# A change to a kernel

A Trainium2 kernel in raw Bass. Each change is traced through the code before it is run; then its result is given, and at the end why.

## The inputs

From the reference program:

~~~python
kernel_name = 'mk_vit_tower_d1_tok_img256_r4_03af98'
~~~

The reference program's inputs, by name, type and shape:

~~~text
x: float32 [4, 1, 1024, 64]
L0_tok_d_gamma_batched: float32 [1024, 1024]
L0_tok_Wq: float32 [64, 64]
L0_tok_bq: float32 [64]
L0_tok_Wk: float32 [64, 64]
L0_tok_bk: float32 [64]
L0_tok_Wv: float32 [64, 64]
L0_tok_bv: float32 [64]
L0_tok_Wo: float32 [64, 64]
L0_tok_bo: float32 [64]
L0_tok_prelu_a: float32 []
L0_attn_qkv_w: float32 [64, 192]
L0_attn_qkv_b: float32 [192]
L0_attn_proj_w: float32 [64, 64]
L0_attn_proj_b: float32 [64]
L0_attn_rpb_table: float32 [127, 8]
L0_ffn_gamma: float32 [64]
L0_ffn_beta: float32 [64]
L0_ffn_Wr: float32 [64, 8]
L0_ffn_br: float32 [8]
L0_ffn_W1: float32 [8, 64, 128]
L0_ffn_b1: float32 [8, 128]
L0_ffn_W2: float32 [8, 128, 64]
L0_ffn_b2: float32 [8, 64]
~~~

## The kernel

This version passes the check below. Parts that the changes do not touch are left out, as marked.

~~~python
import numpy as np
import concourse.bass as bass
from concourse import mybir
from contextlib import ExitStack
def vit_tower_kernel(nc, x_t, gamma_t, tok_pack, aug_pack, wide_pack, b2_rows, rpb_rev, out):
    fp32 = mybir.dt.float32
    bf16 = mybir.dt.bfloat16
    ALU = mybir.AluOpType
    ACT = mybir.ActivationFunctionType
    AX = mybir.AxisListType.X
    P = 128
    D, N_ALL = x_t.shape
    T = gamma_t.shape[0]
    B = N_ALL // T
    NT = T // P
    HALF = T // 2
    NH, RPB = rpb_rev.shape
    DH = D // NH
    G = B * NH
    PARTS = 3
    E = b2_rows.shape[0] // PARTS
# ... lines 22 to 24 left out
    VC = 32
    FW = 2 * P
    CH = 512
    NCH = N_ALL // CH
    KX = 96
# ... lines 30 to 35 stand in the diff
    f_scratch = nc.dram_tensor("bias_parts", [G, PARTS, FW], bf16).ap()
    out_v = out.rearrange("(n p) d -> p n d", p=P)
    ctx = ExitStack()
    with ctx:
        def sb(name, shape, dt):
            return ctx.enter_context(nc.sbuf_tensor(name, shape, dt))
        def sem(name):
            return ctx.enter_context(nc.semaphore(name))
        gamma_sb = sb("gamma_sb", [P, NT, T], fp32)
        x_all = sb("x_all", [KX, N_ALL], fp32)
        tok_w = sb("tok_w", [D, tok_pack.shape[1]], fp32)
# ... lines 47 to 64 stand in the diff
        b2_rest = sb("b2_rest", [PARTS * E, D], fp32)
        b2_p = sb("b2_p", [P, PARTS, D], bf16)
        rpb_s = sb("rpb_s", [NH, RPB], fp32)
        f_diff = sb("f_diff", [NH, FW], fp32)
        f_rest = sb("f_rest", [NH, FW], fp32)
        f_p = sb("f_p", [NH, PARTS, FW], bf16)
        ident = sb("ident", [P, P], fp32)
        ident_b = sb("ident_b", [P, P], bf16)
# ... lines 73 to 75 left out
        rank = sb("rank", [P, B * NT, E], fp32)
# ... lines 77 to 89 left out
        h_all = sb("h_all", [P, B * NT, D], fp32)
        xc = sb("xc", [P, 2, NT, D], fp32)
        sq = sb("sq", [P, NT, D], fp32)
        hn = sb("hn", [P, 2, NT, D], fp32)
# ... lines 94 to 98 left out
        rstd = sb("rstd", [P, 2, NT], fp32)
        shrink = sb("shrink", [P, 2, 4, NT], fp32)
        vv_t = sb("vv_t", [P, HALF], fp32)
        hn_t = sb("hn_t", [D + 1, T], fp32)
# ... lines 103 to 111 left out
        probs = sb("probs", [P, 4, T], fp32)
        nmax = sb("nmax", [P, 2, NT], fp32)
        max_rest = sb("max_rest", [P, 2, NT], fp32)
        max_p = sb("max_p", [P, 2, PARTS, NT], bf16)
        max_t = sb("max_t", [PARTS * NT, P], bf16)
# ... lines 117 to 123 stand in the diff
        hot1 = sb("hot1", [P, B * NT, E], fp32)
        hot2 = sb("hot2", [P, B * NT, E], fp32)
        top1 = sb("top1", [P, B * NT], fp32)
        top2 = sb("top2", [P, B * NT], fp32)
        rk = sb("rk", [P, B * NT], fp32)
        gap = sb("gap", [P, B * NT], fp32)
        e_gap = sb("e_gap", [P, B * NT], fp32)
        den = sb("den", [P, B * NT], fp32)
        w_top1 = sb("w_top1", [P, B * NT], fp32)
        w_top2 = sb("w_top2", [P, B * NT], fp32)
        w_full = sb("w_full", [P, B * NT, E], fp32)
        w_rest = sb("w_rest", [P, B * NT, E], fp32)
        w_p = sb("w_p", [P, B * NT, PARTS, E], bf16)
        xn_all = gamma_sb[0:D + 1, 0:N_ALL // T, :].rearrange("p b t -> p (b t)")
        wt_all = gamma_sb[:, NT // 2:NT // 2 + N_ALL // (2 * T), :].rearrange("p b t -> p (b t)").bitcast(bf16)
# ... lines 139 to 142 left out
        ps = ctx.enter_context(nc.psum_tensor("ps", [P, 8, 512], fp32))
        tok_w_loaded = sem("tok_w_loaded")
        wide_loaded = sem("wide_loaded")
        small_loaded = sem("small_loaded")
        aug_loaded = sem("aug_loaded")
# ... lines 148 to 176 left out
        xc_ready = sem("xc_ready")
        sq_ready = sem("sq_ready")
# ... lines 179 to 181 left out
        hn_ready = sem("hn_ready")
# ... lines 183 to 193 left out
        qk_stored = [sem(f"qk_stored{i}") for i in range(PARTS)]
# ... lines 195 to 199 left out
        s1_reduced = [sem(f"s1_reduced{i}") for i in range(2)]
# ... lines 201 to 205 left out
        exp_done = [sem(f"exp_done{i}") for i in range(2)]
        pv_done = [sem(f"pv_done{i}") for i in range(4)]
        o_copied = [sem(f"o_copied{u}") for u in range(RING)]
        o_turned = sem("o_turned")
        o_normed = sem("o_normed")
# ... lines 211 to 220 stand in the diff
        w_turned = sem("w_turned")
        w_t_copied = sem("w_t_copied")
        up_done = sem("up_done")
# ... lines 224 to 231 left out
        res_seq = sem("res_seq")
# ... lines 233 to 244 left out
        def _(sp):
            sp.dma_start(tok_w[:, :], tok_pack).then_inc(tok_w_loaded, 16)
            sp.dma_start(x_all[0:D, 0:T], x_t[:, 0:T]).then_inc(x_loaded[0], 16)
            gamma_v = gamma_t.rearrange("(s p) t -> p s t", p=P)
            sp.dma_start(gamma_sb[:, 0:2, :], gamma_v[:, 0:2, :]).then_inc(gamma_loaded[0], 16)
            sp.dma_start(wide_w[:, :], wide_pack).then_inc(wide_loaded, 16)
# ... lines 251 to 265 left out
            def load_head(g, u):
                rows = PARTS * DH
# ... lines 268 to 329 left out
        def _(pool):
# ... lines 331 to 336 left out
            def ones_where(m, base, pattern, mult):
                return gp.affine_select(out=m, in_=m, compare_op=ALU.not_equal, fill=1.0, base=base,
                                        pattern=pattern, channel_multiplier=mult)
            after(gp.memset(ident[:, :], 0.0))
            ones_where(ident[:, :], 0, [[-1, P]], 1).then_inc(ident_ready, 1)
            for m, value in ((f_diff[:, :], 0.0), (b2_p[:, :, :], 0.0), (q_ring[D:P, :, :], 0.0),
                             (k_ring[D:P, :, :], 0.0), (k_ring[MAXROW:MAXROW + PARTS, :, :], 1.0)):
# ... lines 344 to 350 stand in the diff
            for m in (ident_b[:, :], pair_sum[:, :], pick[:, :, :]):
                after(gp.memset(m, 0.0))
            after(ones_where(ident_b[:, :], 0, [[-1, P]], 1))
# ... lines 354 to 360 left out
            def power(n):
                par = n % 2
                pool.wait_ge(var_ready, n + 1)
                gp.tensor_tensor(varm[:, par, :], var[:, par, :], inv_d[:, :], ALU.mult).then_inc(vare_ready, 1)
                pool.wait_ge(vare_ready, n * 2 + 1)
                gp.tensor_tensor(vare[:, par, :], varm[:, par, :], eps_s[:, :], ALU.add).then_inc(vare_ready, 1)
                pool.wait_ge(vare_ready, n * 2 + 2)
# ... lines 368 to 374 stand in the diff
                    pool.wait_ge(s1_reduced[1], g * (NT // 2) + NT // 2)
                    pool.wait_ge(max_turned[v], g2 + 1)
                    k = g * 3
                    def step(n, ins):
                        ins.then_inc(max_seq, 1)
                        pool.wait_ge(max_seq, k + n)
                    p0, p1, p2 = (max_p[:, v, i, :] for i in range(PARTS))
                    step(1, gp.tensor_tensor(p0, nmax[:, v, :], zeros[:, :], ALU.add))
# ... lines 383 to 393 stand in the diff
                def then(ins):
                    step[0] += 1
# ... lines 396 to 403 left out
                gp.tensor_tensor(rstd[:, par, :], rstd[:, par, :], w[:, 3, :], ALU.mult).then_inc(rstd_ready, 1)
        @block.scalar
        def _(act):
            A = nc.scalar
            def square(n):
                act.wait_ge(xc_ready, n + 1)
                act.wait_ge(var_ready, n)
                A.activation(sq[:, :, :], xc[:, n % 2, :, :], ACT.Square).then_inc(sq_ready, 1)
            def flat(a, b, rows=P):
                return ps[0:rows, a:b, :].rearrange("p a n -> p (a n)")
            def leave_g(b):
# ... lines 415 to 417 left out
                A.activation(g_t[:, b % 2, :], flat(4, 6, KX), ACT.Copy).then_inc(g_copied, 1)
                act.wait_ge(vt_projected, b + 1)
                act.wait_ge(v_turned, b)
                A.activation(vt_s[:, :], ps[:, 6, :], ACT.Copy).then_inc(vt_copied, 1)
# ... lines 422 to 439 left out
            for b in range(B + 1):
                for u in range(2 * NT):
# ... lines 442 to 457 left out
                    if u == 12 and b > 0:
# ... lines 459 to 461 left out
                        A.activation(qk_h[:, :], flat(6, 8), ACT.Identity,
                                     scale=qk_scale[:, 0:1]).then_inc(qk_h_ready, 1)
# ... lines 464 to 479 left out
            def output_copy(g, u):
                act.wait_ge(pv_done[3], g * (NT // 4) + 1)
                act.wait_ge(o_turned, g - 1)
                A.activation(o_t[:, :], ps[:, PVB, 0:2 * P], ACT.Copy).then_inc(o_copied[(u - 1) % RING], 1)
            def attend_act(it, first, last):
                for u in range(RING):
                    g = it * RING + u
                    for s in range(NT):
                        for j in range(2):
# ... lines 489 to 491 left out
                            A.activation(probs[:, s % 4, HALF * j:HALF * (j + 1)], ps[:, S2A + j, :],
                                         ACT.Exp).then_inc(exp_done[j], 1)
# ... lines 494 to 497 left out
            attend_act(0, True, False)
            with act.Fori(1, G // RING - 1) as it:
# ... lines 500 to 525 stand in the diff
                act.wait_ge(ffn_done, n)
                A.activation(ye_t[:, :], ps[:, 6, :], ACT.Copy).then_inc(ye_copied, 1)
            def experts_act(c2, first):
                for i in range(2):
                    n = c2 * 2 + i
                    for e2 in range(E // 2):
                        act.wait_ge(up_done, n * (E // 2) + (e2 + 1))
                        if not (first and i == 0 and e2 < 2):
                            act.wait_ge(hid_scaled[(2 * e2 - 3) % 4], n * 2 + e2 // 2)
                        A.activation(hid[:, e2 % 2, :], flat(2 * (e2 % 2), 2 * (e2 % 2) + 2),
# ... lines 536 to 541 stand in the diff
            leave_ye(NCH - 1)
        @block.vector
        def _(dve):
# ... lines 545 to 547 left out
                def step(ins):
                    count[0] += 1
                    ins.then_inc(counter, 1)
                    dve.wait_ge(counter, base + count[0])
# ... lines 552 to 554 left out
            V.memset(x_all[D:KX, 0:T], 1.0).then_inc(x_ones, 1)
# ... lines 556 to 559 left out
            for b in range(1, B):
                V.memset(x_all[D:KX, T * b:T * (b + 1)], 1.0).then_inc(x_ones, 1)
            for e in range(E):
                V.memset(rank[:, :, e:e + 1], float(E - e))
            def small_tables():
# ... lines 565 to 569 left out
                step(V.tensor_tensor(f_rest[:, :], f_diff[:, :], f_p[:, 0, :], ALU.subtract))
                step(V.tensor_copy(f_p[:, 1, :], f_rest[:, :]))
                V.tensor_tensor(f_p[:, 2, :], f_rest[:, :], f_p[:, 1, :], ALU.subtract).then_inc(f_ready, 1)
                rows = slice(0, PARTS * E)
                step(V.tensor_copy(b2_p[rows, 0, :], b2_r[:, :]))
# ... lines 575 to 580 stand in the diff
                par = n % 2
                step = chain(norm_seq, 2 * n)
                step(V.tensor_reduce(mean[:, par, :], src, AX, ALU.add))
                step(V.tensor_scalar(nmean[:, par, :], mean[:, par, :], -1.0 / D, None, ALU.mult))
                V.tensor_tensor(xc[:, par, :, :], src, over_d(nmean[:, par, :]), ALU.add).then_inc(xc_ready, 1)
            def norm_var(n):
                dve.wait_ge(sq_ready, n + 1)
                V.tensor_reduce(var[:, n % 2, :], sq[:, :, :], AX, ALU.add).then_inc(var_ready, 1)
# ... lines 589 to 594 stand in the diff
                dve.wait_ge(s1_ready, g * NT + (s + 1))
                bank = S1A + 2 * (s % 2)
                V.tensor_reduce(nmax[:, par, s:s + 1], ps[:, bank:bank + 2, :].rearrange("p a n -> p (a n)"),
                                AX, ALU.max, negate=True).then_inc(s1_reduced[s % 2], 1)
            first = 0
            for b in range(B + 1):
                n = b - 1
                for u in range(2 * NT):
                    if b < B:
# ... lines 604 to 609 left out
                        V.tensor_tensor(gated[:, at % 4, :], ps[:, at % 3, :],
                                        gamma_sb[:, s, HALF * j:HALF * (j + 1)], ALU.mult).then_inc(tok_gated, 1)
# ... lines 612 to 619 left out
                    if u == 3:
                        dve.wait_ge(y_turned, b)
                        if n == 0:
                            dve.wait_ge(wide_loaded, 16)
                        bo_m = bo_b.rearrange("p (a b d) -> p a b d", a=1, b=1).to_broadcast([P, NT // 2, 2, D])
                        V.tensor_tensor(y_s[:, :, :].rearrange("p (j c) d -> p c j d", j=2),
                                        ps[:, 7, :].rearrange("p (c j d) -> p c j d", j=2, d=D), bo_m,
                                        ALU.add).then_inc(y_read, 1)
                        dve.wait_ge(y_read, b)
                        V.tensor_scalar(neg_s[:, :, :], y_s[:, :, :], 0.0, alpha, ALU.min, ALU.mult).then_inc(y_seq, 1)
                    if u == 4:
                        dve.wait_ge(y_seq, b)
                        V.scalar_tensor_tensor(out=h_n, in0=y_s[:, :, :], scalar=0.0, in1=neg_s[:, :, :],
                                               op0=ALU.max, op1=ALU.add).then_inc(h_ready, 1)
# ... lines 634 to 639 left out
                    if u == 13:
                        dve.wait_ge(qk_h_ready, b)
                        dve.wait_ge(qk_m_ready, n)
                        V.scalar_tensor_tensor(out=qk_rest[:, :], in0=ps[:, 6:8, :].rearrange("p a n -> p (a n)"),
                                               scalar=qk_scale[:, 0:1], in1=qk_h[:, :], op0=ALU.mult,
                                               op1=ALU.subtract).then_inc(qk_r_ready, 1)
                    if u == 14:
# ... lines 647 to 649 left out
                        V.tensor_tensor(qk_l[:, :], qk_rest[:, :], qk_m[:, :], ALU.subtract).then_inc(qk_l_ready, 1)
            def normalize(n):
                dve.wait_ge(o_turned, n + 1)
                o_v = ps[:, MISC, 0:2 * P].rearrange("p (c j x) -> p c j x", c=2, x=VC)
                rec_v = o_rec[:, :].rearrange("p (c j o) -> p c j o", c=2, o=1)
                V.reciprocal(rec_v, o_v[:, :, :, DH:DH + 1]).then_inc(rec_ready, 1)
                dve.wait_ge(rec_ready, n + 1)
# ... lines 657 to 662 stand in the diff
                    for s in range(NT):
                        if not (last and u >= RING - 2):
                            if s == 0:
                                dve.wait_ge(max_split, g + 1)
# ... lines 667 to 717 stand in the diff
                    dve.wait_ge(out_stored[i], stored)
                V.tensor_tensor(out_s[:, i, :, :], ps[:, 7, 0:CH // P * D].rearrange("p (m d) -> p m d", d=D),
                                h_all[:, ds(n * (CH // P), CH // P), :], ALU.add).then_inc(out_ready, 1)
            def experts_dve(c2, first):
                for i in range(2):
                    n = c2 * 2 + i
                    for e in range(E):
                        dve.wait_ge(hid_ready[(e // 2) % 2], n * 2 + (e // 4 + 1))
                        dve.wait_ge(spread_done, n * E + (e + 1))
                        if not (first and i == 0 and e < 4):
# ... lines 728 to 733 stand in the diff
            with dve.Fori(1, NCH // 2) as c2:
                experts_dve(c2, False)
            residual(NCH - 1, 1, 16 * (NCH // 2 - 1) + 1)
        @block.tensor
        def _(pe):
            mm = nc.tensor.matmul
            def turn_four(dst_bank, src, done):
                for c in range(NT // 2):
                    last = nc.tensor.transpose(ps[:, dst_bank, P * c:P * (c + 1)], src[:, P * c:P * (c + 1)],
                                               ident[:, :])
                last.then_inc(done, 1)
            def turn(src, bank, done):
                for m in range(NT):
                    c = m % (NT // 2)
                    last = nc.tensor.transpose(ps[0:D, bank + m // (NT // 2), P * c:P * (c + 1)], src(m), ident[:, :])
                last.then_inc(done, 1)
            pe.wait_ge(tok_w_loaded, 16)
            mm(ps[0:D + 1, 3, 0:D + 1], wq_t, wk_t, start=True, stop=True)
            mm(ps[0:D + 1, 3, P:P + D], wv_t, wo_s, start=True, stop=True).then_inc(folded, 1)
# ... lines 753 to 810 left out
            first = 0
# ... lines 812 to 869 left out
            def scores_by_key(g, s, u):
                for j in range(2):
                    pe.wait_ge(exp_done[j], g * NT + (s + 1))
# ... lines 873 to 880 left out
            def values(it, g, m, u):
                if m == 0 and not (isinstance(g, int) and g == 0):
                    pe.wait_ge(o_copied[(u - 1) % RING], it + (2 if u else 1))
                for j in range(2):
                    pe.wait_ge(exp_done[j], g * NT + (m + 2))
# ... lines 886 to 889 left out
            def turn_output(before, copied, maxima):
                pe.wait_ge(o_copied[before], copied)
                pe.wait_ge(max_copied, maxima)
# ... lines 893 to 898 stand in the diff
                    ahead = not (last and u >= RING - 2)
                    start, end = first and u == 0, last and u == RING - 1
# ... lines 901 to 905 left out
                    for s in range(NT):
# ... lines 907 to 915 left out
                        if s == 1 and not end:
                            if not (first and u < 2):
                                pe.wait_ge(o_normed, g - 1)
                            turn_maxima(g + 1, (u + 1) % 2)
                        if s == 4 and end:
# ... lines 921 to 926 stand in the diff
            attend_pe(G // RING - 1, False, True)
            for m in (NT - 2, NT - 1):
                values(G // RING - 1, G - 1, m, RING - 1)
# ... lines 930 to 964 stand in the diff
                   start=(e < 2), stop=(e >= E - 2)).then_inc(down_done[e % 4], 1)
            def finish(n, first):
                if not first:
# ... lines 968 to 975 left out
            def experts_pe(c2, first):
                for i in range(2):
                    n = c2 * 2 + i
                    start = first and i == 0
                    for e2 in range(E // 2):
                        if not (start and e2 < 2):
                            pe.wait_ge(hid_ready[e2 % 2], n * 2 + e2 // 2)
# ... lines 983 to 991 left out
                        for k in range(2):
                            if e2:
                                if e2 == 1 and k == 0 and not start:
                                    pe.wait_ge(ye_copied, n)
# ... lines 996 to 1002 stand in the diff
                experts_pe(c2, False)
            for k in range(2):
                down(NCH - 1, E - 2 + k)
            finish(NCH - 1, False)
def kernel(**inputs):
    import concourse.bacc as bacc
    from concourse.bass_utils import run_bass_kernel_spmd
    a = {k: np.asarray(v) for k, v in inputs.items()}
    x = a["x"]
    tok = lambda n: a["L0_tok_" + n]
    att = lambda n: a["L0_attn_" + n]
# ... lines 1014 to 1033 stand in the diff
    nc = bacc.Bacc("TRN2", target_bir_lowering=False, num_devices=1)
    feeds, args = {}, []
    for name, v in arrays.items():
        v = np.ascontiguousarray(v)
        feeds[name] = v
        args.append(nc.dram_tensor(name, v.shape, mybir.dt.from_np(v.dtype), kind="ExternalInput").ap())
# ... lines 1040 to 1043 left out
~~~

## The check

Each version is built for the chip and then run in the instruction-level simulator with its race detector on. The run must end, and the outputs must be finite and agree with the reference within bounds. A version can fail by a data race, a semaphore race, a deadlock, NaN or inf, wrong values, a read of memory that it has not written, or a refusal by the build. The simulator fills memory that was never written with NaN and refuses most reads of bytes that still belong to an earlier tile.

## Change 1, to the kernel above

~~~diff
--- before.py
+++ after.py
@@ -30,6 +30,7 @@
     EPS = 1e-5
     SCALE = float(DH) ** -0.5
     LOWEST = -3.0e38
+    RT = N_ALL // P // 2
     ds = bass.ds
     qk_scratch = nc.dram_tensor("qk_parts", [G, 2, PARTS, DH, T], bf16).ap()
     v_scratch = nc.dram_tensor("v_padded", [G, P, NT * VC], fp32).ap()
@@ -47,18 +48,19 @@
         A = D + 1
         wq_t, wk_t, wv_t = (tok_w[:, A * i:A * (i + 1)] for i in range(3))
         wo_s = tok_w[:, 3 * A:3 * A + D]
-        gam_c = tok_w[:, 3 * A + D:3 * A + D + 1]
-        bet_c = tok_w[:, 3 * A + D + 1:3 * A + D + 2]
         aug_w = sb("aug_w", [D + 1, aug_pack.shape[1]], fp32)
         qk_w = aug_w[:, 0:2 * D]
         vv_w = aug_w[:, 2 * D:3 * D]
-        proj_a = aug_w[:, 3 * D:4 * D]
-        wr_a = aug_w[:, 4 * D:4 * D + E]
-        w1_a = aug_w[:, 4 * D + E:].rearrange("p (e h) -> p e h", e=E)
+        wr_a = aug_w[:, 3 * D:3 * D + E]
+        w1_a = aug_w[:, 3 * D + E:].rearrange("p (e h) -> p e h", e=E)
         wide_w = sb("wide_w", [P, wide_pack.shape[1]], fp32)
         w2_s = wide_w[:, 0:E * D].rearrange("p (e d) -> p e d", e=E)
         bo_b = wide_w[:, E * D:E * D + D]
         alpha = wide_w[:, E * D + D:E * D + D + 1]
+        proj_s = wide_w[:, E * D + D + 1:E * D + 2 * D + 1]
+        proj_b, gam_c, bet_c = (wide_w[:, E * D + 2 * D + i:E * D + 2 * D + i + 1] for i in (1, 2, 3))
+        proj2 = sb("proj2", [P, P], fp32)
+        wr_pad = sb("wr_pad", [D + 1, VC], fp32)
         wqk = sb("wqk", [KX, KX], fp32)
         wvo = sb("wvo", [KX, D], fp32)
         b2_r = sb("b2_r", [PARTS * E, D], fp32)
@@ -117,7 +119,9 @@
         o_t = sb("o_t", [P, 2 * P], fp32)
         o_rec = sb("o_rec", [P, NT], fp32)
         attn = sb("attn", [P, NT, G * DH], fp32)
-        ao_t = sb("ao_t", [D + 1, 2, T], fp32)
+        ao_t = sb("ao_t", [P, HALF], fp32)
+        pt_s = sb("pt_s", [P, HALF], fp32)
+        lg_t = sb("lg_t", [P, HALF], fp32)
         lg = sb("lg", [P, B * NT, E], fp32)
         lg2 = sb("lg2", [P, B * NT, E], fp32)
         eq = sb("eq", [P, B * NT, E], fp32)
@@ -211,10 +215,16 @@
         wt_cleared = sem("wt_cleared")
         ao_turned = sem("ao_turned")
         ao_t_copied = sem("ao_t_copied")
+        weights_padded = sem("weights_padded")
         proj_done = sem("proj_done")
+        pt_copied = sem("pt_copied")
+        pt_turned = sem("pt_turned")
         xn_turned = sem("xn_turned")
         xn_ready = sem("xn_ready")
         routed = sem("routed")
+        lg_t_copied = sem("lg_t_copied")
+        lg_turned = sem("lg_turned")
+        lg_read = sem("lg_read")
         gap_ready = sem("gap_ready")
         e_gap_ready = sem("e_gap_ready")
         w_split = sem("w_split")
@@ -344,7 +354,7 @@
                 after(gp.memset(m, value))
             after(gp.memset(v_pad[:, :, :, :], 0.0))
             after(gp.memset(v_pad[:, :, :, DH:DH + 1], 1.0))
-            for m, value in ((hn_t[D:D + 1, :], 1.0), (ao_t[D:D + 1, :, :], 1.0)):
+            for m, value in ((hn_t[D:D + 1, :], 1.0), (proj2[:, :], 0.0), (wr_pad[:, :], 0.0)):
                 after(gp.memset(m, value))
             gp.memset(flip_b[:, :], 0.0).then_inc(pads_ready, 1)
             pool.wait_ge(pads_ready, 1)
@@ -368,7 +378,7 @@
                 return gp.tensor_tensor(rstd[:, par, :], vare[:, par, :], half_pow[:, :], ALU.pow)
             for b in range(B):
                 power(b).then_inc(rstd_ready, 1)
-            with pool.Fori(0, G // 2) as g2:
+            def split_maxima(g2):
                 for v in range(2):
                     g = g2 * 2 + v
                     pool.wait_ge(s1_reduced[0], g * (NT // 2) + NT // 2)
@@ -383,11 +393,14 @@
                     step(2, gp.tensor_tensor(max_rest[:, v, :], nmax[:, v, :], p0, ALU.subtract))
                     step(3, gp.tensor_tensor(p1, max_rest[:, v, :], zeros[:, :], ALU.add))
                     gp.tensor_tensor(p2, max_rest[:, v, :], p1, ALU.subtract).then_inc(max_split, 1)
+            split_maxima(0)
             pool.wait_ge(h_ready, B)
             gp.memset(wt_all, 0.0).then_inc(wt_cleared, 1)
             pool.wait_ge(wt_cleared, 1)
             gp.memset(xn_all[D:D + 1, :], 1.0).then_inc(wt_cleared, 1)
             pool.wait_ge(wt_cleared, 2)
+            with pool.Fori(1, G // 2) as g2:
+                split_maxima(g2)
             for b in range(B):
                 n, par = B + b, (B + b) % 2
                 step = [5 * b]
@@ -500,26 +513,38 @@
                 attend_act(it, False, False)
             attend_act(G // RING - 1, False, True)
             output_copy(G, 0)
+            def logits_copy(h):
+                act.wait_ge(routed, 2 * h + 2)
+                act.wait_ge(lg_turned, h)
+                A.activation(lg_t[:, :], ps[:, 7 if h else 4, :], ACT.Copy).then_inc(lg_t_copied, 1)
+            def xn_copy(b):
+                act.wait_ge(xn_turned, b + 1)
+                for j in range(2):
+                    rows = slice(D * j, D * (j + 1))
+                    last = A.activation(xn_all[0:D, T * b + HALF * j:T * b + HALF * (j + 1)], ps[rows, 1, :],
+                                        ACT.Identity, scale=gam_c[0:D, :], bias=bet_c[0:D, :])
+                last.then_inc(xn_ready, 1)
+            def exp_gap(h):
+                act.wait_ge(gap_ready, h + 1)
+                A.activation(e_gap[:, RT * h:RT * (h + 1)], gap[:, RT * h:RT * (h + 1)], ACT.Exp
+                             ).then_inc(e_gap_ready, 1)
+            def weights_copy(b):
+                act.wait_ge(w_turned, b + 1)
+                A.activation(wt_all[0:PARTS * E, T * b:T * (b + 1)],
+                             ps[:, 4 + b if b < 2 else 7, :].bitcast(bf16)[0:PARTS * E, 0:T],
+                             ACT.Copy).then_inc(w_t_copied, 1)
             act.wait_ge(wt_cleared, 2)
-            for t in range(B + 1):
-                if t < B:
-                    act.wait_ge(ao_turned, t + 1)
-                    if t >= 2:
-                        act.wait_ge(proj_done, t - 1)
-                    A.activation(ao_t[0:D, t % 2, :], flat(2 * (t % 2), 2 * (t % 2) + 2, D),
-                                 ACT.Copy).then_inc(ao_t_copied, 1)
-                    square(B + t)
-                if t > 0:
-                    b = t - 1
-                    act.wait_ge(xn_turned, t)
-                    A.activation(xn_all[0:D, T * b:T * (b + 1)], flat(2 * (b % 2), 2 * (b % 2) + 2, D), ACT.Identity,
-                                 scale=gam_c, bias=bet_c).then_inc(xn_ready, 1)
-            act.wait_ge(gap_ready, 1)
-            A.activation(e_gap[:, :], gap[:, :], ACT.Exp).then_inc(e_gap_ready, 1)
-            for b in range(B):
-                act.wait_ge(w_turned, b + 1)
-                A.activation(wt_all[0:PARTS * E, T * b:T * (b + 1)], ps[:, b, :].bitcast(bf16)[0:PARTS * E, 0:T],
-                             ACT.Copy).then_inc(w_t_copied, 1)
+            logits_copy(0)
+            act.wait_ge(ao_turned, B)
+            A.activation(ao_t[:, :], ps[:, 0, :], ACT.Copy).then_inc(ao_t_copied, 1)
+            act.wait_ge(proj_done, B)
+            A.activation(pt_s[:, :], ps[:, 2, :], ACT.Identity, bias=proj_b).then_inc(pt_copied, 1)
+            xn_copy(B - 2)
+            square(2 * B - 1)
+            exp_gap(0)
+            xn_copy(B - 1)
+            for b in range(2):
+                weights_copy(b)
             def leave_ye(n):
                 for k in (2, 3):
                     act.wait_ge(down_done[k], n * 2 + 2)
@@ -536,6 +561,12 @@
                                      ACT.Gelu).then_inc(hid_ready[e2 % 2], 1)
                         if e2 == 0 and not (first and i == 0):
                             leave_ye(n - 1)
+                        if first and i == 0 and e2 == 0:
+                            logits_copy(1)
+                        if first and i == 0 and e2 == 2:
+                            exp_gap(1)
+                        if first and i == 1 and e2 < 2:
+                            weights_copy(2 + e2)
             experts_act(0, True)
             with act.Fori(1, NCH // 2) as c2:
                 experts_act(c2, False)
@@ -575,6 +606,11 @@
                 step(V.tensor_tensor(b2_rest[:, :], b2_r[:, :], b2_p[rows, 0, :], ALU.subtract))
                 step(V.tensor_copy(b2_p[rows, 1, :], b2_rest[:, :]))
                 V.tensor_tensor(b2_p[rows, 2, :], b2_rest[:, :], b2_p[rows, 1, :], ALU.subtract).then_inc(b2_ready, 1)
+                dve.wait_ge(wide_loaded, 16)
+                dve.wait_ge(aug_loaded, 16)
+                for j in range(2):
+                    V.tensor_copy(proj2[D * j:D * (j + 1), D * j:D * (j + 1)], proj_s[D * j:D * (j + 1), :])
+                V.tensor_copy(wr_pad[:, 0:E], wr_a).then_inc(weights_padded, 1)
             def over_d(m):
                 return m.rearrange("p (m o) -> p m o", o=1).to_broadcast([P, NT, D])
             def norm_center(src, n):
@@ -589,6 +625,13 @@
             def norm_scale(n):
                 dve.wait_ge(rstd_ready, n + 1)
                 dve.wait_ge(xc_ready, n + 1)
+                if n >= B:
+                    V.tensor_tensor(hn[:, n % 2, :, :].rearrange("p (c j) d -> p j c d", j=2),
+                                    xc[:, n % 2, :, :].rearrange("p (j c) d -> p j c d", j=2),
+                                    rstd[:, n % 2, :].rearrange("p (j c o) -> p j c o", j=2, o=1
+                                                                ).to_broadcast([P, 2, NT // 2, D]),
+                                    ALU.mult).then_inc(hn_ready, 1)
+                    return
                 V.tensor_tensor(hn[:, n % 2, :, :], xc[:, n % 2, :, :], over_d(rstd[:, n % 2, :]),
                                 ALU.mult).then_inc(hn_ready, 1)
             def row_max(g, s, par):
@@ -657,6 +700,39 @@
                 V.tensor_tensor(attn[:, :, ds(n * DH, DH)].rearrange("p (j c) d -> p c j d", c=2),
                                 o_v[:, :, :, 0:DH], rec_v.to_broadcast([P, 2, NT // 2, DH]),
                                 ALU.mult).then_inc(o_normed, 1)
+            def attention_copy(b):
+                dve.wait_ge(ao_turned, b + 1)
+                V.tensor_copy(ao_t[:, :], ps[:, 0, :]).then_inc(ao_t_copied, 1)
+            def projection_copy(b):
+                dve.wait_ge(proj_done, b + 1)
+                V.tensor_scalar(pt_s[:, :], ps[:, 2, :], proj_b, None, ALU.add).then_inc(pt_copied, 1)
+            def residual_center(b):
+                h_b = h_all[:, NT * b:NT * (b + 1), :]
+                dve.wait_ge(pt_turned, b + 1)
+                V.tensor_tensor(h_b.rearrange("p (j c) d -> p c j d", j=2), h_b.rearrange("p (j c) d -> p c j d", j=2),
+                                ps[:, 3, :].rearrange("p (c j d) -> p c j d", j=2, d=D),
+                                ALU.add).then_inc(res_seq, 1)
+                dve.wait_ge(res_seq, b + 1)
+                norm_center(h_b, B + b)
+            def square_var(b):
+                par = (B + b) % 2
+                dve.wait_ge(xc_ready, B + b + 1)
+                V.tensor_tensor(sq[:, :, :], xc[:, par, :, :], xc[:, par, :, :], ALU.mult).then_inc(sq_ready, 1)
+                norm_var(B + b)
+            def scale_xn(b):
+                norm_scale(B + b)
+                dve.wait_ge(wt_cleared, 2)
+                dve.wait_ge(xn_turned, b + 1)
+                for j in range(2):
+                    rows = slice(D * j, D * (j + 1))
+                    last = V.tensor_scalar(xn_all[0:D, T * b + HALF * j:T * b + HALF * (j + 1)], ps[rows, 1, :],
+                                           gam_c[0:D, :], bet_c[0:D, :], ALU.mult, ALU.add)
+                last.then_inc(xn_ready, 1)
+            WITHIN = {(2, 0): [(attention_copy, 0)], (2, 1): [(projection_copy, 0)], (2, 2): [(residual_center, 0)],
+                      (2, 3): [(square_var, 0), (attention_copy, 1)], (2, 5): [(projection_copy, 1)],
+                      (2, 6): [(residual_center, 1)], (2, 7): [(square_var, 1)],
+                      (3, 0): [(scale_xn, 0)], (3, 1): [(attention_copy, 2)], (3, 2): [(projection_copy, 2)],
+                      (3, 3): [(residual_center, 2)], (3, 4): [(square_var, 2)], (3, 6): [(scale_xn, 1)]}
             def attend_dve(it, first, last):
                 for u in range(RING):
                     g = it * RING + u
@@ -667,51 +743,58 @@
                             row_max(g + 2, s, u % 2)
                         if s == 5 and not (first and u == 0):
                             normalize(g - 1)
+                        for stage, b in WITHIN.get((u, s), []) if last else []:
+                            stage(b)
             attend_dve(0, True, False)
             with dve.Fori(1, G // RING - 1) as it:
                 attend_dve(it, False, False)
             attend_dve(G // RING - 1, False, True)
             normalize(G - 1)
-            for t in range(B + 1):
-                if t < B:
-                    h_b = h_all[:, NT * t:NT * (t + 1), :]
-                    dve.wait_ge(proj_done, t + 1)
-                    V.tensor_tensor(h_b, h_b, ps[:, 4 + t % 2, :].rearrange("p (m d) -> p m d", d=D),
-                                    ALU.add).then_inc(res_seq, 1)
-                    dve.wait_ge(res_seq, t + 1)
-                    norm_center(h_b, B + t)
-                    norm_var(B + t)
-                if t > 0:
-                    norm_scale(B + t - 1)
-            def over_e(m):
-                return m[:, :].rearrange("p (m o) -> p m o", o=1).to_broadcast([P, B * NT, E])
             step = chain(route_seq, 0)
-            dve.wait_ge(routed, B)
-            step(V.tensor_copy(lg[:, :, :], ps[:, 6, 0:B * NT * E].rearrange("p (m e) -> p m e", e=E)))
-            step(V.tensor_reduce(top1[:, :], lg[:, :, :], AX, ALU.max))
-            step(V.tensor_tensor(eq[:, :, :], lg[:, :, :], over_e(top1), ALU.is_equal))
-            step(V.tensor_tensor(eq[:, :, :], eq[:, :, :], rank[:, :, :], ALU.mult))
-            step(V.tensor_reduce(rk[:, :], eq[:, :, :], AX, ALU.max))
-            step(V.tensor_tensor(hot1[:, :, :], rank[:, :, :], over_e(rk), ALU.is_equal))
-            step(V.scalar_tensor_tensor(out=lg2[:, :, :], in0=hot1[:, :, :], scalar=LOWEST, in1=lg[:, :, :],
-                                        op0=ALU.mult, op1=ALU.add))
-            step(V.tensor_reduce(top2[:, :], lg2[:, :, :], AX, ALU.max))
-            V.tensor_tensor(gap[:, :], top2[:, :], top1[:, :], ALU.subtract).then_inc(gap_ready, 1)
-            step(V.tensor_tensor(eq[:, :, :], lg2[:, :, :], over_e(top2), ALU.is_equal))
-            step(V.tensor_tensor(eq[:, :, :], eq[:, :, :], rank[:, :, :], ALU.mult))
-            step(V.tensor_reduce(rk[:, :], eq[:, :, :], AX, ALU.max))
-            step(V.tensor_tensor(hot2[:, :, :], rank[:, :, :], over_e(rk), ALU.is_equal))
-            dve.wait_ge(e_gap_ready, 1)
-            step(V.tensor_scalar(den[:, :], e_gap[:, :], 1.0, None, ALU.add))
-            step(V.reciprocal(w_top1[:, :], den[:, :]))
-            step(V.tensor_tensor(w_top2[:, :], w_top1[:, :], e_gap[:, :], ALU.mult))
-            step(V.tensor_tensor(hot1[:, :, :], hot1[:, :, :], over_e(w_top1), ALU.mult))
-            step(V.tensor_tensor(hot2[:, :, :], hot2[:, :, :], over_e(w_top2), ALU.mult))
-            step(V.tensor_tensor(w_full[:, :, :], hot1[:, :, :], hot2[:, :, :], ALU.add))
-            step(V.tensor_copy(w_p[:, :, 0, :], w_full[:, :, :]))
-            step(V.tensor_tensor(w_rest[:, :, :], w_full[:, :, :], w_p[:, :, 0, :], ALU.subtract))
-            step(V.tensor_copy(w_p[:, :, 1, :], w_rest[:, :, :]))
-            V.tensor_tensor(w_p[:, :, 2, :], w_rest[:, :, :], w_p[:, :, 1, :], ALU.subtract).then_inc(w_split, 1)
+            def tiles(m, h):
+                return m[:, RT * h:RT * (h + 1)]
+            def tiles_e(m, h):
+                return m[:, RT * h:RT * (h + 1), :]
+            def over_e(m, h):
+                return tiles(m, h).rearrange("p (m o) -> p m o", o=1).to_broadcast([P, RT, E])
+            def first_of(logits, top, hot, h):
+                step(V.tensor_reduce(tiles(top, h), tiles_e(logits, h), AX, ALU.max))
+                step(V.tensor_tensor(tiles_e(eq, h), tiles_e(logits, h), over_e(top, h), ALU.is_equal))
+                step(V.tensor_tensor(tiles_e(eq, h), tiles_e(eq, h), tiles_e(rank, h), ALU.mult))
+                step(V.tensor_reduce(tiles(rk, h), tiles_e(eq, h), AX, ALU.max))
+                step(V.tensor_tensor(tiles_e(hot, h), tiles_e(rank, h), over_e(rk, h), ALU.is_equal))
+            def route_first(h):
+                dve.wait_ge(lg_turned, h + 1)
+                lg_v = ps[:, 7 if h else 5, :].rearrange("p (c t x) -> p c t x", t=4, x=VC)[:, :, :, 0:E]
+                step(V.tensor_copy(tiles_e(lg, h).rearrange("p (t c) e -> p c t e", t=4), lg_v))
+                first_of(lg, top1, hot1, h)
+            def route_second(h):
+                step(V.scalar_tensor_tensor(out=tiles_e(lg2, h), in0=tiles_e(hot1, h), scalar=LOWEST,
+                                            in1=tiles_e(lg, h), op0=ALU.mult, op1=ALU.add))
+                first_of(lg2, top2, hot2, h)
+                V.tensor_tensor(tiles(gap, h), tiles(top2, h), tiles(top1, h), ALU.subtract).then_inc(gap_ready, 1)
+            def route_weights(h):
+                dve.wait_ge(e_gap_ready, h + 1)
+                step(V.tensor_scalar(tiles(den, h), tiles(e_gap, h), 1.0, None, ALU.add))
+                step(V.reciprocal(tiles(w_top1, h), tiles(den, h)))
+                step(V.tensor_tensor(tiles(w_top2, h), tiles(w_top1, h), tiles(e_gap, h), ALU.mult))
+                step(V.tensor_tensor(tiles_e(hot1, h), tiles_e(hot1, h), over_e(w_top1, h), ALU.mult))
+                step(V.tensor_tensor(tiles_e(hot2, h), tiles_e(hot2, h), over_e(w_top2, h), ALU.mult))
+                step(V.tensor_tensor(tiles_e(w_full, h), tiles_e(hot1, h), tiles_e(hot2, h), ALU.add))
+            def route_parts(h):
+                p0, p1, p2 = (w_p[:, RT * h:RT * (h + 1), i, :] for i in range(PARTS))
+                step(V.tensor_copy(p0, tiles_e(w_full, h)))
+                step(V.tensor_tensor(tiles_e(w_rest, h), tiles_e(w_full, h), p0, ALU.subtract))
+                step(V.tensor_copy(p1, tiles_e(w_rest, h)))
+                V.tensor_tensor(p2, tiles_e(w_rest, h), p1, ALU.subtract).then_inc(w_split, 1)
+            route_first(0)
+            norm_scale(2 * B - 2)
+            residual_center(B - 1)
+            norm_var(2 * B - 1)
+            route_second(0)
+            route_weights(0)
+            norm_scale(2 * B - 1)
+            route_parts(0)
             def residual(n, i, stored):
                 dve.wait_ge(ffn_done, n + 1)
                 if stored is not None:
@@ -728,6 +811,8 @@
                             dve.wait_ge(down_done[e % 4], n * 2 + e // 4)
                         V.tensor_tensor(hid_w[:, e % 4, :], hid[:, (e // 2) % 2, CH * (e % 2):CH * (e % 2 + 1)],
                                         ps[:, 4 + e % 2, :], ALU.mult).then_inc(hid_scaled[e % 4], 1)
+                        if first and i == 0 and e in (1, 3, 5, 6):
+                            {1: route_first, 3: route_second, 5: route_weights, 6: route_parts}[e](1)
                         if e == 3 and not (first and i == 0):
                             residual(n - 1, 1 - i, None if first else c2 * 16 + (1 if i else -15))
             experts_dve(0, True)
@@ -893,6 +978,53 @@
                 for c in range(2):
                     last = nc.tensor.transpose(ps[:, MISC, P * c:P * (c + 1)], o_t[:, P * c:P * (c + 1)], ident[:, :])
                 last.then_inc(o_turned, 1)
+            def turn_attention(b):
+                if b == 0:
+                    for i in range(2):
+                        pe.wait_ge(s1_reduced[i], G * NT // 2)
+                for c in range(NT // 2):
+                    for j in range(2):
+                        last = mm(ps[D * j:D * (j + 1), 0, P * c:P * (c + 1)],
+                                  attn[:, NT // 2 * j + c, D * b:D * (b + 1)], ident[:, :], start=True, stop=True)
+                last.then_inc(ao_turned, 1)
+            def project_attention(b):
+                pe.wait_ge(ao_t_copied, b + 1)
+                mm(ps[:, 2, :], proj2[:, :], ao_t[:, :], start=True, stop=True).then_inc(proj_done, 1)
+            def turn_projection(b):
+                pe.wait_ge(pt_copied, b + 1)
+                pe.wait_ge(res_seq, b)
+                turn_four(3, pt_s, pt_turned)
+            def turn_norm(b):
+                pe.wait_ge(hn_ready, B + b + 1)
+                pe.wait_ge(xn_ready, b)
+                for c in range(NT // 2):
+                    last = nc.tensor.transpose(ps[:, 1, P * c:P * (c + 1)],
+                                               hn[:, b % 2, 2 * c:2 * c + 2, :].rearrange("p m d -> p (m d)"),
+                                               ident[:, :])
+                last.then_inc(xn_turned, 1)
+            def logits(b):
+                pe.wait_ge(xn_ready, b + 1)
+                for j in range(2):
+                    t = 2 * (b % 2) + j
+                    last = mm(ps[VC * t:VC * (t + 1), 7 if b >= 2 else 4, :], wr_pad[:, :],
+                              xn_all[:, T * b + HALF * j:T * b + HALF * (j + 1)], start=True, stop=True)
+                last.then_inc(routed, 1)
+            def turn_logits(h):
+                pe.wait_ge(lg_t_copied, h + 1)
+                turn_four(7 if h else 5, lg_t, lg_turned)
+            def turn_weights(b):
+                pe.wait_ge(w_split, b // 2 + 1)
+                if b == 3:
+                    pe.wait_ge(w_t_copied, 3)
+                for m in range(NT):
+                    last = nc.tensor.transpose(
+                        ps[:, 4 + b if b < 2 else 7, :].bitcast(bf16)[0:PARTS * E, P * m:P * (m + 1)],
+                        w_p[:, NT * b + m, :, :].rearrange("p a e -> p (a e)"), ident_b[:, :])
+                last.then_inc(w_turned, 1)
+            WITHIN = {(2, 0): [(turn_attention, 0)], (2, 1): [(project_attention, 0)], (2, 3): [(turn_projection, 0)],
+                      (2, 4): [(turn_attention, 1)], (2, 5): [(project_attention, 1)],
+                      (2, 7): [(turn_projection, 1)], (3, 1): [(turn_norm, 0)], (3, 2): [(turn_attention, 2)],
+                      (3, 3): [(project_attention, 2)], (3, 5): [(turn_projection, 2)], (3, 7): [(turn_norm, 1)]}
             def attend_pe(it, first, last):
                 for u in range(RING):
                     g = it * RING + u
@@ -921,6 +1053,8 @@
                             pe.wait_ge(o_normed, g - 1)
                         if s == 4 and not start:
                             turn_output((u - 1) % RING, it + (2 if u else 1), G if end else g + 2)
+                        for stage, b in WITHIN.get((u, s), []) if last else []:
+                            stage(b)
             attend_pe(0, True, False)
             with pe.Fori(1, G // RING - 1) as it:
                 attend_pe(it, False, False)
@@ -930,35 +1064,21 @@
             pe.wait_ge(o_normed, G - 1)
             turn_output(RING - 1, G // RING + 1, G)
             pe.wait_ge(b2_ready, 1)
+            for j in range(2):
+                pe.wait_ge(exp_done[j], G * NT + 1)
+            for b in range(2):
+                logits(b)
             pe.wait_ge(o_normed, G)
-            for t in range(B + 1):
-                if t < B:
-                    if t >= 2:
-                        pe.wait_ge(xn_ready, t - 1)
-                    turn(lambda m: attn[:, m, D * t:D * (t + 1)], 2 * (t % 2), ao_turned)
-                    pe.wait_ge(ao_t_copied, t + 1)
-                    if t >= 2:
-                        pe.wait_ge(res_seq, t - 1)
-                    for m in range(NT):
-                        last = mm(ps[:, 4 + t % 2, D * m:D * (m + 1)], ao_t[:, t % 2, P * m:P * (m + 1)], proj_a,
-                                  start=True, stop=True)
-                    last.then_inc(proj_done, 1)
-                if t > 0:
-                    b = t - 1
-                    pe.wait_ge(hn_ready, B + t)
-                    turn(lambda m: hn[:, (B + b) % 2, m, :], 2 * (b % 2), xn_turned)
-                    pe.wait_ge(xn_ready, t)
-                    for m in range(NT):
-                        last = mm(ps[:, 6, E * (NT * b + m):E * (NT * b + m + 1)],
-                                  xn_all[:, T * b + P * m:T * b + P * (m + 1)], wr_a, start=True, stop=True)
-                    last.then_inc(routed, 1)
-            pe.wait_ge(w_split, 1)
-            for b in range(B):
-                for m in range(NT):
-                    last = nc.tensor.transpose(ps[:, b, :].bitcast(bf16)[0:PARTS * E, P * m:P * (m + 1)],
-                                               w_p[:, NT * b + m, :, :].rearrange("p a e -> p (a e)"), ident_b[:, :])
-                last.then_inc(w_turned, 1)
-            pe.wait_ge(w_t_copied, B)
+            turn_attention(B - 1)
+            turn_logits(0)
+            project_attention(B - 1)
+            turn_norm(B - 2)
+            turn_projection(B - 1)
+            turn_norm(B - 1)
+            for b in range(2):
+                turn_weights(b)
+            pe.wait_ge(w_t_copied, 2)
+            pe.wait_ge(xn_ready, B)
             def down(n, e):
                 pe.wait_ge(hid_scaled[e % 4], n * 2 + (e // 4 + 1))
                 mm(ps[D * (e % 2):D * (e % 2 + 1), 6, :], w2_s[:, e, :], hid_w[:, e % 4, :],
@@ -996,7 +1116,16 @@
                                 down(n, 2 * e2 - 2 + k)
                             elif not start:
                                 down(n - 1, E - 2 + k)
+                        if start and e2 == 0:
+                            for b in range(2, B):
+                                logits(b)
+                        if start and e2 == 1:
+                            turn_logits(1)
+                        if first and i == 1 and e2 < 2:
+                            turn_weights(2 + e2)
                         if e2 == 1 and not start:
+                            if first:
+                                pe.wait_ge(w_t_copied, B)
                             finish(n - 1, first and i == 1)
             experts_pe(0, True)
             with pe.Fori(1, NCH // 2) as c2:
@@ -1014,20 +1143,22 @@
     ffn = lambda n: a["L0_ffn_" + n]
     def aug(w, bias):
         return np.concatenate([w, bias.reshape(1, -1)], axis=0)
+    def twice(w):
+        return np.concatenate([w.reshape(w.shape[0], -1)] * 2, axis=0)
     w1 = ffn("W1")
     w2 = ffn("W2")
     arrays = {
         "x_t": x.reshape(-1, x.shape[-1]).T,
         "gamma_t": tok("d_gamma_batched").T,
         "tok_pack": np.concatenate([aug(tok("Wq"), tok("bq")).T, aug(tok("Wk"), tok("bk")).T,
-                                    aug(tok("Wv"), tok("bv")).T, tok("Wo"), ffn("gamma").reshape(-1, 1),
-                                    ffn("beta").reshape(-1, 1)], axis=1),
-        "aug_pack": np.concatenate([aug(att("qkv_w"), att("qkv_b")), aug(att("proj_w"), att("proj_b")),
-                                    aug(ffn("Wr"), ffn("br")),
+                                    aug(tok("Wv"), tok("bv")).T, tok("Wo")], axis=1),
+        "aug_pack": np.concatenate([aug(att("qkv_w"), att("qkv_b")), aug(ffn("Wr"), ffn("br")),
                                     aug(w1.transpose(1, 0, 2).reshape(w1.shape[1], -1), ffn("b1"))], axis=1),
         "wide_pack": np.concatenate([w2.transpose(1, 0, 2).reshape(w2.shape[1], -1),
                                      np.broadcast_to(tok("bo"), (w2.shape[1], tok("bo").size)),
-                                     np.broadcast_to(tok("prelu_a").reshape(1, 1), (w2.shape[1], 1))], axis=1),
+                                     np.broadcast_to(tok("prelu_a").reshape(1, 1), (w2.shape[1], 1)),
+                                     twice(att("proj_w")), twice(att("proj_b")), twice(ffn("gamma")),
+                                     twice(ffn("beta"))], axis=1),
         "b2_rows": np.concatenate([ffn("b2")] * 3, axis=0),
         "rpb_rev": att("rpb_table").T[:, ::-1],
     }
~~~

### Trace

1. The diff, in order.
- `RT`: half of the 128-token tiles.
- Weights: proj, gamma and beta move from `aug_w`/`tok_w` to `wide_w`; `proj2` and `wr_pad` are new.
- Buffers: `ao_t` shrinks to [P, HALF]; `pt_s` and `lg_t` are new. Semaphores: `weights_padded`, `pt_*`, `lg_*`.
- Pool: memsets of `proj2` and `wr_pad`; the `wt_all`/`xn_all` clear moves to after `split_maxima(0)`.
- ACT: `logits_copy`, `xn_copy`, `exp_gap`, `weights_copy`, partly inside the experts.
- DVE: the padded weights, a reordered `hn`, `WITHIN` stages, routing in two halves.
- PE: `WITHIN` stages on banks 0 to 3, logits on 4/5/7, weights on 4/5/7.
- Host: the packs follow.

2. Shapes. `proj2[D*j:...]` in a [P, P] tile gives D=64; banks of 512 give HALF=512, T=1024, NT=8. The constants for halves and weights match B=4, `RT`=16, E=8, NCH=8, RING=4; NH=8 heads give G=32. `wide_pack` gains 64+3 columns after E*D+D+1; `proj_s` ends at E*D+2D+1 and `proj_b, gam_c, bet_c` follow at i=1,2,3. Agrees. `aug_w` now holds qkv (3D), Wr, W1, as the slices say. SBUF per partition: 8 KiB of `ao_t` goes, about 6.9 KiB comes, so the total does not grow.

3. Are `proj2` and `wr_pad` written before use? Pool zeroes them before `flip_b`, whose memset raises `pads_ready`. DVE then fills them in `small_tables`; its opening waits are in lines left out, but it already writes over Pool's memset of `b2_p` there. Whether that wait covers the later memsets is not printed. No line waits on `weights_padded`. The first PE read is at (2,1), after `pe.wait_ge(ao_t_copied, 1)`, raised by a much later DVE instruction. The Trainium skill's DMA-free engine account calls the VectorE queue strict FIFO, so that later completion follows the copies. PE's `wr_pad` read also follows `b2_ready` and the `xn_ready` waits.

4. Does clearing `wt_all` early hit live gamma? DVE's last gated multiply (b=B-1) precedes the u==4 `h_ready` of b=B, and Pool waits `h_ready` B. `xn_all` covers rows 0..64 of slots 0-3, `wt_all` slots 4-5, disjoint. Lines 139 to 142 are left out; no printed line names another alias.

5. Layouts. `hn` index 2c+j takes `xc` index 4j+c; the transpose of chunk c puts tile 4j+c at rows 64j, columns 128c, and `xn_all[..., T*b+HALF*j+...]` receives it. `turn_attention` puts tile 4j+c likewise; the block-diagonal `proj2` keeps rows; after `turn_four`, `"p (c j d)"` matches `h_b` as `(j c)`. Logits block t=2(b%2)+j, chunk c becomes tile 4t+c, as `"p (t c) e -> p c t e"` says. All three agree.

6. Is data ready at each `WITHIN` slot of the last trip (g=28..31)? Attention batch 0 needs heads 0-7, batch 2 at (3,2) heads 16-23; `turn_maxima` at (2,1) already waits `o_normed` 13. Batch 3 waits `o_normed` G. Banks 0-3: (2,0) waits `s1_reduced` 128 on both parities, and DVE reduces no further scores for u>=2.

7. Can PE and DVE deadlock at these slots? DVE (2,0),(2,1) wait for PE (2,0),(2,1). DVE (2,2) waits `pt_turned` 1 from PE (2,3), which needs only `pt_copied` 1. DVE (2,3) waits PE (2,4). `normalize(29)` waits `turn_output` at (2,4). PE (2,7) needs `pt_copied` 2 from DVE (2,5) and `res_seq` 1. DVE (3,0) raises `hn_ready` 5 before waiting `xn_turned` 1 from PE (3,1). DVE (3,3) waits PE (3,5); PE (3,4) waits `o_normed` 30, raised at DVE (2,5). DVE (3,6) raises `hn_ready` 6, PE (3,7) answers. ACT has no stage there. No cycle.

8. Reuse. Bank 0 is rewritten after PE waited `ao_t_copied`; bank 2 after `pt_copied`; bank 3 after `res_seq` b; bank 1 after `xn_ready` b. `pt_s` is overwritten only after `proj_done` b+1, issued behind the previous turn; the Trainium skill's TensorE page has matmuls completing in order. `hn` slot 0 is rewritten by n=6 after DVE saw `xn_turned` 1. `sq`: ACT's last square waits `var_ready` 7.

9. Can mixed incrementers confuse a wait? `ao_t_copied`: DVE gives 1-3, ACT gives 4 after `ao_turned` 4, behind PE's wait for 3. `xn_ready`: DVE 1-2, ACT 3-4, after `xn_turned` 3, for which PE waited 2. `sq_ready`: ACT 4, DVE 7, ACT 8 after `var_ready` 7. Each is ordered.

10. The middle stretch. PE: logits 0,1 (after `exp_done` 257, so bank 4 is free), attention 3, logits turn into bank 5, project, norm 2, projection 3, norm 3. ACT: `routed` 2, `ao_turned` 4, `proj_done` 4, `xn_turned` 3, square, gap, `xn_turned` 4. DVE: `lg_turned` 1, `hn` 6, `pt_turned` 4, var, route, `e_gap_ready` 1, `hn` 7, parts. Every wait is answered by an earlier item. Before experts PE holds `w_t_copied` 2, `xn_ready` 4 and, through `hn_ready` 8, the bank 3 read.

11. Experts, n=0. PE e2=0 issues logits 2,3 in bank 7; normalize's read closed by `o_normed` G. ACT copies after its first Gelu; PE turns at e2=1. DVE blocks after e=1 for `lg_turned` 2, but PE's e2=1 needs at most `hid_scaled` of e=0,1, already raised. `exp_gap(1)` after Gelu e2=2 needs route_second from e=3; DVE e=5 waits for it. `w_split` 2 comes at e=6.

12. n=1. PE turns weights 2 into bank 7 after `w_split` 2, so the logits read is over; weights 3 waits `w_t_copied` 3; `finish(0)` waits 4. ACT does `leave_ye(0)` before weights 2, which meets PE's `ye_copied` wait at e2=1; its Gelu e2=1 needs `hid_scaled[3]` 2, from n=0. DVE's residual waits `ffn_done` only at e=3. Batches 2,3 are needed from n=4, later. Progress holds.

13. Legality. Outputs start at partitions 0/32/64/96, one bank each; the bf16 transposes write 1024×2 bytes, one bank. VectorE takes one tensor from PSUM per instruction, and a pointer scalar does not count; Pool touches only SBUF.

14. The riskiest access is the unsignalled `proj2` read, closed by DVE order behind `ao_t_copied`; the residual doubt is the left-out opening of `small_tables` and where `aug_loaded` is raised. No printed line yields a fault, so the forecast is a pass.

Verdict before the run: it passes the check (chance of passing: 76 in 100).

### Result

The version passed the check.

## Why change 1 passed

A near version deadlocked:

~~~text
DeadlockException: Deadlock detected!
simulate(): machine quiescent with 19 timeline(s) still parked — deadlock:
  core 0 I-1506: parked on SemWait { wait: SyncWait { sync_type: semaphore, id: 200, ant_name: Some("xn_turned"), wait_mode: sem_ge_imm, wait_value: Some(3), wait_reg: None }, receive_overhead_ns: 8 }
  core 0 I-2425: parked on SemWait { wait: SyncWait { sync_type: semaphore, id: 199, ant_name: Some("pt_turned"), wait_mode: sem_ge_imm, wait_value: Some(4), wait_reg: None }, receive_overhead_ns: 7 }
[cut]
~~~

From that version to this one:

~~~diff
--- before.py
+++ after.py
@@ -789,6 +789,6 @@
                 V.tensor_tensor(p2, tiles_e(w_rest, h), p1, ALU.subtract).then_inc(w_split, 1)
             route_first(0)
+            norm_scale(2 * B - 2)
             residual_center(B - 1)
-            norm_scale(2 * B - 2)
             norm_var(2 * B - 1)
             route_second(0)
~~~

The easiest place to break is the hand-off between DVE and PE after the attention loop. PE issues `project_attention(B - 1)`, `turn_norm(B - 2)`, `turn_projection(B - 1)` in that order. `turn_norm(2)` waits `hn_ready` 7, which only `norm_scale(6)` raises; `turn_projection(3)`, behind it, raises `pt_turned` to 4, for which `residual_center(3)` waits. DVE must therefore run `norm_scale(2 * B - 2)` before `residual_center(B - 1)`, and the passing version does.

The near version swaps those two lines. DVE then parks in `residual_center(3)` with `norm_scale(6)` behind it, PE parks on `hn_ready` 7 with `turn_projection(3)` behind it, and neither moves.

The message fits. I-2425 waits `pt_turned` 4, a value only `residual_center(3)` asks for. I-1506 waits `xn_turned` 3, asked for only by ACT's `xn_copy(B - 2)`, a victim of the stalled `turn_norm(2)`. PE's own wait is in the cut part, so that link comes from the code.

The rule comes from the code: an engine's later instructions cannot pass its own unmet wait, so each queue must list a producer before a wait whose answer depends on it.

The trace in hindsight. The forecast was right. Step 10 decided it: it sets the PE, ACT and DVE lists side by side with `hn` 6 ahead of `pt_turned` 4, the very order the near version reverses, though it does not single that pair out.

Step 6 is false on two points: "`turn_maxima` at (2,1) already waits `o_normed` 13" has the wrong count, since g is 30 there and it waits `o_normed` 29, and it cannot cover `turn_attention(0)`, which PE issues at (2,0), before it. The wait then behind PE is the one at (1,1), `o_normed` 28, giving heads 0-27, and batch 0 needs only heads 0-7.

Step 3 left the opening of `small_tables` unseen; the pass shows no fault there in the simulator. A chip was not run.

To carry over. When work is interleaved across engines by hand, write each queue's order side by side and check that no wait stands ahead of the instruction that, through another engine's queue, its own answer depends on.
